# First version of a hand-synchronised graph-attention layer with residual and layer norm, covering projection, score preparation, the masked matmul loop and the epilogue

A Trainium2 kernel in raw Bass, reviewed for correctness before it was run.

## The reference

~~~python
import numpy as np
import jax
import jax.numpy as jnp
def _softmax(x, axis=-1):
    return jax.nn.softmax(x, axis=axis)
def _gelu(x):
    return jax.nn.gelu(x, approximate=True)
def _silu(x):
    return jax.nn.silu(x)
def _sigmoid(x):
    return jax.nn.sigmoid(x)
def _layernorm(x, axis=-1, eps=1e-05):
    m = jnp.mean(x, axis=axis, keepdims=True)
    v = jnp.var(x, axis=axis, keepdims=True)
    return (x - m) / jnp.sqrt(v + eps)
def _scatter_add(tgt, idx, src, axis=0):
    return tgt.at[idx].add(src)
def _segment_sum(src, seg, n):
    return jax.ops.segment_sum(src, seg, n)
kernel_name = 'mk_adj_resnorm_d1_adj_r2_269e8a'
def setup_inputs(seed: int=0):
    np.random.seed(seed)
    _w = jnp.asarray
    def _rec_inputs():
        import jax
        import jax.numpy as jnp
        _gk = jax.random.key(seed)
        x = -9.806e-05 + 1 * jax.random.normal(jax.random.fold_in(_gk, 1), (8192, 128), jnp.float32)
        _a = jax.random.bernoulli(jax.random.fold_in(_gk, 2), 0.000976562, (8192, 8192))
        _a = jnp.logical_or(_a, jnp.swapaxes(_a, -1, -2))
        _a = jnp.logical_or(_a, jnp.eye(8192, dtype=bool))
        _af = _a.astype(jnp.float32)
        adj = _af
        return (x, adj)
    x, adj = _rec_inputs()
    def _L0_gnn_setup():
        import jax, jax.numpy as jnp
        import numpy as np
        N, F_IN, HEADS, F_OUT = (2048, 128, 4, 32)
        DENSITY = 0.05
        key = jax.random.key(seed)
        k_x, k_adj, k_w, k_as, k_ad, k_b = jax.random.split(key, 6)
        x = jax.random.normal(k_x, (N, F_IN), dtype=jnp.float32)
        adj = (jax.random.uniform(k_adj, (N, N)) < DENSITY).astype(jnp.float32)
        adj = jnp.maximum(adj, jnp.eye(N, dtype=jnp.float32))
        weight = jax.random.normal(k_w, (HEADS * F_OUT, F_IN), dtype=jnp.float32) * 0.1
        att_src = jax.random.normal(k_as, (1, HEADS, F_OUT), dtype=jnp.float32) * 0.1
        att_dst = jax.random.normal(k_ad, (1, HEADS, F_OUT), dtype=jnp.float32) * 0.1
        bias = jax.random.normal(k_b, (HEADS * F_OUT,), dtype=jnp.float32) * 0.1
        return {'x': x, 'adj_matrix': adj, 'weight': weight, 'att_src': att_src, 'att_dst': att_dst, 'bias': bias}
    _L0_gnn_all = _L0_gnn_setup()
    _L0_gnn_in = {k: v for k, v in _L0_gnn_all.items() if k in ('weight', 'att_src', 'att_dst', 'bias')}
    del _L0_gnn_all
    return {'x': x, 'adj': adj, 'L0_gnn_weight': _L0_gnn_in['weight'], 'L0_gnn_att_src': _L0_gnn_in['att_src'], 'L0_gnn_att_dst': _L0_gnn_in['att_dst'], 'L0_gnn_bias': _L0_gnn_in['bias']}
def reference(x, adj, L0_gnn_weight, L0_gnn_att_src, L0_gnn_att_dst, L0_gnn_bias):
    import jax
    import jax.numpy as jnp
    def _L0_gnn_ref(x, adj_matrix, weight, att_src, att_dst, bias):
        import jax, jax.numpy as jnp
        import numpy as np
        N, F_IN, HEADS, F_OUT = (2048, 128, 4, 32)
        DENSITY = 0.05
        n = x.shape[0]
        heads = att_src.shape[1]
        f_out = weight.shape[0] // heads
        h_prime = (x @ weight.T).reshape(n, heads, f_out)
        alpha_src = jnp.sum(h_prime * att_src, axis=-1)
        alpha_dst = jnp.sum(h_prime * att_dst, axis=-1)
        C = alpha_src[None, :, :] + alpha_dst[:, None, :]
        adj_t = adj_matrix.T[..., None]
        tau = adj_t * jnp.exp(jnp.maximum(0.2 * C, C))
        tau_sum = jnp.sum(tau, axis=1, keepdims=True)
        att_weights = tau / tau_sum
        z = jnp.einsum('mnh,nhf->mhf', adj_t * att_weights, h_prime)
        return z.reshape(n, heads * f_out) + bias
    x = _layernorm(x + _L0_gnn_ref(x, adj, L0_gnn_weight, L0_gnn_att_src, L0_gnn_att_dst, L0_gnn_bias), axis=-1)
    return x
_drawn_inputs = setup_inputs
def setup_inputs(seed=0):
    import zlib
    import numpy as np
    out = dict(_drawn_inputs(seed))
    spreads = {}
    factors = {}
    for name, (base, spread) in spreads.items():
        noise = np.random.default_rng([zlib.crc32(name.encode()), seed]).standard_normal(out[name].shape)
        drawn = base * np.exp(spread * noise) if base else spread * noise
        out[name] = jnp.asarray(drawn.astype(out[name].dtype))
    for name, factor in factors.items():
        out[name] = (out[name] * factor).astype(out[name].dtype)
    return out
~~~

## The kernel

A first version; none has passed the check yet.

The kernel computes dense-adjacency GAT attention, residual and layer norm without forming per-edge exponentials. It splits exp(leaky_relu(s+d)) into a positive and a negative branch, chosen by a 0/1 fp8 mask that is ANDed with the adjacency. Source features scaled by exp(s) and exp(0.2s) are held as fp16 hi/lo pairs, and TensorE accumulates numerators and denominators together in PSUM. ScalarE and VectorE build masks into a ring of four slots, GpSimd loads the adjacency with a cast and runs the epilogue, and the score and residual loads are double-buffered by chunk.

~~~python
from contextlib import ExitStack
import concourse.bass as bass
from concourse import mybir
P = 128
F32 = mybir.dt.float32
FP16 = mybir.dt.float16
FP8 = mybir.dt.float8e4
U16 = mybir.dt.uint16
ALU = mybir.AluOpType
ACT = mybir.ActivationFunctionType
AX_X = mybir.AxisListType.X
EPS = 1e-5
SLOPE = 0.2
LO = 2.0 ** 11
HI_SCALE = 2.0 ** 8
STEEP = 2.0 ** 64
def gat_kernel(nc, x, xT, adj, weight, weightT, att_src, att_dst, bias, out):
    N, F = x.shape
    H, FO = att_src.shape[1], att_src.shape[2]
    assert F == P and H * FO == P and H == 4
    NT = N // P
    G = 4
    NG = NT // G
    MB = 4
    MC = MB * P
    NCH = N // MC
    W = FO + 1
    VA = 4 * W
    VQ = 2 * W
    RING = 4
    SPLIT = 2
    XB = 8
    NXB = NT // XB
    NQ = 4
    QT = NT // NQ
    assert QT * H * W == MB * H * VA
    scratch = nc.dram_tensor("dst_scores_dram", (NT, H, P), F32, kind="Internal").ap()
    with ExitStack() as ctx:
        def sb(name, shape, dt):
            return ctx.enter_context(nc.sbuf_tensor(name, shape, dt))
        def sem(name):
            return ctx.enter_context(nc.semaphore(name))
        psum = ctx.enter_context(nc.psum_tensor("psum", [P, 2 * MB, 512], F32))
        vals_am = sb("vals_am", [P, NT, H, VA], FP16)
        vals_a = sb("vals_a", [P, NT, H, VQ], FP16)
        masks_raw = sb("masks_raw", [P, RING * H * G * MC // 4], F32)
        masks = masks_raw[:].bitcast(FP8).rearrange("p (r h t m) -> p r h t m", r=RING, h=H, t=G)
        masks16 = masks_raw[:].bitcast(U16).rearrange("p (r h x) -> p r h x", r=RING, h=H)
        feat = masks_raw[:].rearrange("p (t h f) -> p t h f", t=NT, h=H)
        adj8 = sb("adj8", [P, RING, G, MC], FP8)
        adj16 = adj8[:].rearrange("p r t m -> p r (t m)").bitcast(U16)
        drow = sb("drow", [P, 2, MB, H, P], F32)
        xt_sb = sb("xt_sb", [P, 2, XB * P], F32)
        x_res = sb("x_res", [P, 2, MB, F], F32)
        stage_raw = sb("stage_raw", [P, MB * H * VA], F32)
        parts = stage_raw[:].rearrange("p (g s k w) -> p g s k w", g=MB * H, s=2, k=2)
        q_tmp = sb("q_tmp", [P, QT * H * W], F32)
        comb = q_tmp[:, 0:MB * H * VA // 2]
        tot = q_tmp[:, MB * H * VA // 2:MB * H * (VA // 2 + W)].rearrange(
            "p (x w) -> p x w", w=W)
        y = sb("y", [P, MB, F], F32)
        y_out = sb("y_out", [P, MB, F], F32)
        w_nat = sb("w_nat", [P, F], F32)
        w_ext = sb("w_ext", [P, F + 2 * H], F32)
        att_diag = sb("att_diag", [P, 2 * H], F32)
        bias_b = sb("bias_b", [P, F], F32)
        ident = sb("ident", [P, P], F32)
        s_col = sb("s_col", [P, NT, H], F32)
        d_col = sb("d_col", [P, NT, H], F32)
        d_tr = sb("d_tr", [P, 2, P], F32)
        s_max1 = sb("s_max1", [P, H], F32)
        s_max = sb("s_max", [P, H], F32)
        s_neg = sb("s_neg", [P, NT, H], F32)
        s_steep = sb("s_steep", [P, NT, H], F32)
        s_shift = sb("s_shift", [P, NT, H], F32)
        d_shift = sb("d_shift", [P, NT, H], F32)
        p_exp = sb("p_exp", [P, NT, H], F32)
        q_exp = sb("q_exp", [P, NT, H], F32)
        ab_arg = sb("ab_arg", [P, NT, H, 2], F32)
        ab = sb("ab", [P, NT, H, 2], F32)
        den_inv = sb("den_inv", [P, MB * H, 1], F32)
        bn = sb("bn", [P, MB, 6], F32)
        mv = sb("mv", [P, MB, 2], F32)
        rstd = sb("rstd", [P, MB, 1], F32)
        half = sb("half", [P, MB, 1], F32)
        params_loaded = sem("params_loaded")
        att_zeroed = sem("att_zeroed")
        att_loaded = sem("att_loaded")
        xt_loaded = [sem(f"xt_loaded{i}") for i in range(2)]
        ident_zeroed = sem("ident_zeroed")
        ident_ready = sem("ident_ready")
        att_proj = sem("att_proj")
        w_ext_ready = sem("w_ext_ready")
        projected = sem("projected")
        feat_copied = sem("feat_copied")
        scores_copied = sem("scores_copied")
        d_transposed = sem("d_transposed")
        d_tr_ready = sem("d_tr_ready")
        d_stored = sem("d_stored")
        dve_step = sem("dve_step")
        max1_ready = sem("max1_ready")
        max_ready = sem("max_ready")
        exp_args = sem("exp_args")
        exps_ready = sem("exps_ready")
        products = sem("products")
        his_ready = sem("his_ready")
        los_ready = sem("los_ready")
        vals_ready = sem("vals_ready")
        drow_loaded = [sem(f"drow_loaded{i}") for i in range(2)]
        xres_loaded = [sem(f"xres_loaded{i}") for i in range(2)]
        adj_loaded = [sem(f"adj_loaded{i}") for i in range(RING)]
        slot_free = sem("slot_free")
        act_masks = sem("act_masks")
        dve_masks = sem("dve_masks")
        masks_ready = sem("masks_ready")
        block_done = sem("block_done")
        block_free = sem("block_free")
        pool_step = sem("pool_step")
        den_ready = sem("den_ready")
        den_inverted = sem("den_inverted")
        y_ready = sem("y_ready")
        bn_done = sem("bn_done")
        mv_ready = sem("mv_ready")
        out_ready = sem("out_ready")
        out_stored = sem("out_stored")
        xT_b = xT.rearrange("f (b n) -> b f n", b=NXB)
        adj_g = adj.rearrange("(g t p) m -> g p t m", g=NG, t=G)
        x_c = x.rearrange("(c j p) f -> c p j f", c=NCH, j=MB)
        out_c = out.rearrange("(c j p) f -> c p j f", c=NCH, j=MB)
        drow_c = scratch.rearrange("(c j) h p -> c (j h p)", c=NCH)
        block = ctx.enter_context(nc.Block())
        @block.sync
        def _(sp):
            sp.dma_start(w_nat[:], weight).then_inc(params_loaded, 16)
            sp.dma_start(w_ext[:, 0:F], weightT).then_inc(params_loaded, 16)
            sp.dma_start(bias_b[:], bias.rearrange("(a f) -> a f", a=1).to_broadcast([P, F])).then_inc(
                params_loaded, 16)
            sp.wait_ge(att_zeroed, 1)
            for k, att in enumerate((att_src, att_dst)):
                for h in range(H):
                    sp.dma_start(att_diag[h * FO:(h + 1) * FO, k * H + h:k * H + h + 1],
                                 att[0, h, :].rearrange("(f a) -> f a", a=1)).then_inc(att_loaded, 16)
            for b in range(NXB):
                if b >= 2:
                    sp.wait_ge(projected, b - 1)
                sp.dma_start(xt_sb[:, b % 2, :], xT_b[b]).then_inc(xt_loaded[b % 2], 16)
            sp.wait_ge(d_tr_ready, 1)
            sp.dma_start(scratch.rearrange("(k t) h p -> (t h) k p", k=2), d_tr[:]).then_inc(d_stored, 16)
            sp.wait_ge(d_stored, 16)
            def load_scores(c, k):
                sp.dma_start(drow[:, k].rearrange("p j h m -> p (j h m)"),
                             drow_c[bass.ds(c, 1), :].to_broadcast([P, MB * H * P])).then_inc(drow_loaded[k], 16)
            def load_x(c, k):
                sp.dma_start(x_res[:, k], x_c[bass.ds(c, 1)].rearrange("a p j f -> p (a j) f")).then_inc(
                    xres_loaded[k], 16)
            def store_chunk(c):
                sp.wait_ge(out_ready, c + 1)
                sp.dma_start(out_c[bass.ds(c, 1)].rearrange("a p j f -> p (a j) f"), y_out[:]).then_inc(
                    out_stored, 16)
            for k in range(2):
                load_scores(k, k)
                load_x(k, k)
            with sp.Fori(0, NCH // 2 - 1) as i:
                for k in range(2):
                    sp.wait_ge(act_masks, NG * (2 * i + k + 1))
                    sp.wait_ge(dve_masks, NG * (2 * i + k + 1))
                    load_scores(2 * i + k + 2, k)
                    store_chunk(2 * i + k)
                    load_x(2 * i + k + 2, k)
            store_chunk(NCH - 2)
            store_chunk(NCH - 1)
            sp.wait_ge(out_stored, 16 * NCH)
        @block.gpsimd
        def _(pool):
            nc.gpsimd.memset(ident[:], 0.0).then_inc(ident_zeroed, 1)
            pool.wait_ge(ident_zeroed, 1)
            nc.gpsimd.affine_select(out=ident[:], in_=ident[:], compare_op=ALU.not_equal, fill=1.0, base=0,
                                    pattern=[[-1, P]], channel_multiplier=1).then_inc(ident_ready, 1)
            nc.gpsimd.memset(half[:], -0.5).then_inc(pool_step, 1)
            def load_adj(c, g):
                pool.wait_ge(slot_free, NG * c + g + 1)
                pool.dma_start(adj8[:, g % RING],
                               adj_g[g][:, :, bass.ts(c, MC)]).then_inc(adj_loaded[g % RING], 16)
            def bank_pairs(ap):
                return ap.rearrange("p g s k w -> p (g s) k w")
            STEPS = 7
            def combine(c):
                n = 1 + STEPS * c
                pool.wait_ge(block_free, MB * (c + 2))
                pv = bank_pairs(parts)
                cv = comb.rearrange("p (x w) -> p x w", w=W)
                nc.gpsimd.tensor_scalar(pv[:, :, 1, :], pv[:, :, 1, :], 1.0 / LO, None, ALU.mult).then_inc(pool_step, 1)
                pool.wait_ge(pool_step, n + 1)
                nc.gpsimd.tensor_tensor(cv, pv[:, :, 0, :], pv[:, :, 1, :], ALU.add).then_inc(pool_step, 1)
                pool.wait_ge(pool_step, n + 2)
            def total(c):
                n = 1 + STEPS * c
                cv = comb.rearrange("p (x w) -> p x w", w=W)
                abv = ab[:, bass.ts(c, MB)].rearrange("p j h s -> p (j h s)").unsqueeze(2)
                nc.gpsimd.tensor_tensor(cv, cv, abv.to_broadcast([P, 2 * MB * H, W]), ALU.mult).then_inc(pool_step, 1)
                pool.wait_ge(pool_step, n + 3)
                c2 = comb.rearrange("p (x s w) -> p x s w", s=2, w=W)
                nc.gpsimd.tensor_tensor(tot, c2[:, :, 0], c2[:, :, 1], ALU.add).then_inc(den_ready, 1)
            def normalise(c, first=False):
                n = 6 + STEPS * c
                pool.wait_ge(mv_ready, c + 1)
                nc.gpsimd.tensor_scalar(rstd[:], mv[:, :, 1:2], EPS, None, ALU.add).then_inc(pool_step, 1)
                pool.wait_ge(pool_step, n + 1)
                nc.gpsimd.tensor_tensor(rstd[:], rstd[:], half[:], ALU.pow).then_inc(pool_step, 1)
                pool.wait_ge(pool_step, n + 2)
                if not first:
                    pool.wait_ge(out_stored, 16 * c)
                for j in range(MB):
                    last = nc.gpsimd.tensor_scalar(y_out[:, j], y[:, j], mv[:, j, 0:1], rstd[:, j],
                                                   ALU.subtract, ALU.mult)
                last.then_inc(out_ready, 1)
            def residual(c, k, loads):
                n = 4 + STEPS * c
                pool.wait_ge(xres_loaded[k], 16 * loads)
                xv = x_res[:, k]
                nc.gpsimd.tensor_tensor(xv, xv, bias_b[:].unsqueeze(1).to_broadcast([P, MB, F]), ALU.add).then_inc(
                    pool_step, 1)
                pool.wait_ge(den_inverted, c + 1)
                yv = y[:].rearrange("p j (h f) -> p (j h) f", h=H)
                nc.gpsimd.tensor_tensor(yv, tot[:, :, 0:FO], den_inv[:].to_broadcast([P, MB * H, FO]),
                                        ALU.mult).then_inc(pool_step, 1)
                pool.wait_ge(pool_step, n + 2)
                nc.gpsimd.tensor_tensor(y[:], y[:], xv, ALU.add).then_inc(y_ready, 1)
            def chunk(c, k, tail, loads):
                for g in range(NG):
                    load_adj(c, g)
                    if tail:
                        e = c - 1
                        if g == 6:
                            combine(e)
                        if g == 7:
                            total(e)
                        if g == 8:
                            residual(e, 1 - k, loads)
                        if g == 11:
                            normalise(e, first=tail == "first")
            pool.wait_ge(max1_ready, 1)
            nc.gpsimd.partition_all_reduce(s_max[:], s_max1[:], P, bass.bass_isa.ReduceOp.max).then_inc(max_ready, 1)
            pool.wait_ge(params_loaded, 48)
            chunk(0, 0, False, 0)
            chunk(1, 1, "first", 1)
            with pool.Fori(1, NCH // 2) as i:
                chunk(2 * i, 0, True, i)
                chunk(2 * i + 1, 1, True, i + 1)
            combine(NCH - 1)
            total(NCH - 1)
            residual(NCH - 1, 1, NCH // 2)
            normalise(NCH - 1)
        @block.scalar
        def _(act):
            for b in range(NXB):
                act.wait_ge(projected, b + 1)
                src = psum[:, MB * (b % 2):MB * (b % 2 + 1), 0:2 * (F + 2 * H)].rearrange(
                    "p a (t f) -> p a t f", t=2)[:, :, :, 0:F]
                dst = feat[:, b * XB:(b + 1) * XB].rearrange("p (a t) h f -> p a t (h f)", t=2)
                nc.scalar.activation(dst, src, ACT.Copy).then_inc(feat_copied, 1)
            act.wait_ge(exp_args, 1)
            nc.scalar.activation(p_exp[:], s_shift[:], ACT.Exp)
            nc.scalar.activation(q_exp[:], s_shift[:], ACT.Exp, scale=SLOPE)
            nc.scalar.activation(ab[:], ab_arg[:], ACT.Exp).then_inc(exps_ready, 1)
            for q in range(NQ):
                va = vals_am[:, q * QT:(q + 1) * QT].rearrange("p t h w -> p (t h) w")
                vq = vals_a[:, q * QT:(q + 1) * QT].rearrange("p t h w -> p (t h) w")
                pt = stage_raw[:].rearrange("p (x w) -> p x w", w=W)
                qt = q_tmp[:].rearrange("p (x w) -> p x w", w=W)
                act.wait_ge(products, 2 * q + 1)
                nc.scalar.activation(va[:, :, 0:W], pt, ACT.Copy, scale=1.0 / LO).then_inc(his_ready, 1)
                act.wait_ge(products, 2 * q + 2)
                nc.scalar.activation(vq[:, :, 0:W], qt, ACT.Copy, scale=1.0 / LO).then_inc(his_ready, 1)
                nc.scalar.activation(va[:, :, 2 * W:3 * W], qt, ACT.Copy, scale=-1.0 / LO)
                act.wait_ge(los_ready, 2 * q + 2)
                nc.scalar.activation(va[:, :, 3 * W:4 * W], vq[:, :, W:2 * W], ACT.Copy, scale=-1.0).then_inc(
                    vals_ready, 1)
            act.wait_ge(los_ready, 2 * NQ)
            def compare(c, k, g):
                act.wait_ge(slot_free, NG * c + g + 1)
                for h in range(SPLIT):
                    for t in range(G):
                        n = g * G + t
                        last = nc.scalar.activation(
                            masks[:, g % RING, h, t, :].rearrange("p (j m) -> p j m", j=MB), drow[:, k, :, h, :],
                            ACT.Sigmoid, scale=STEEP, bias=s_steep[:, n, h:h + 1], saturate=False)
                last.then_inc(act_masks, 1)
            def copy_out(c, first=False):
                for j in range(MB):
                    if j < MB - 1:
                        act.wait_ge(block_done, (MB - 1) * c + j + 1)
                    else:
                        act.wait_ge(slot_free, RING + NG * (c + 1))
                    if j == 0 and not first:
                        act.wait_ge(den_ready, c)
                    nc.scalar.activation(
                        stage_raw[:, j * H * VA:(j + 1) * H * VA].rearrange("p (a w) -> p a w", a=2),
                        psum[:, 2 * j:2 * j + 2, 0:2 * VA], ACT.Copy).then_inc(block_free, 1)
            def chunk(c, k, loads, tail):
                act.wait_ge(drow_loaded[k], 16 * loads)
                for g in range(NG):
                    compare(c, k, g)
                    if g == 2 and tail:
                        copy_out(c - 1, first=tail == "first")
            chunk(0, 0, 1, False)
            chunk(1, 1, 1, "first")
            with act.Fori(1, NCH // 2) as i:
                chunk(2 * i, 0, i + 1, True)
                chunk(2 * i + 1, 1, i + 1, True)
            copy_out(NCH - 1)
        @block.vector
        def _(dve):
            steps = [0]
            def link(ins):
                steps[0] += 1
                ins.then_inc(dve_step, 1)
                dve.wait_ge(dve_step, steps[0])
            nc.vector.memset(att_diag[:], 0.0).then_inc(att_zeroed, 1)
            dve.wait_ge(params_loaded, 48)
            dve.wait_ge(att_proj, 1)
            nc.vector.tensor_copy(w_ext[:, F:F + 2 * H], psum[:, 2 * MB - 1, 0:2 * H]).then_inc(w_ext_ready, 1)
            for b in range(NXB):
                dve.wait_ge(projected, b + 1)
                src = psum[:, MB * (b % 2):MB * (b % 2 + 1), 0:2 * (F + 2 * H)].rearrange(
                    "p a (t f) -> p a t f", t=2)
                for k, col in enumerate((s_col, d_col)):
                    dst = col[:, b * XB:(b + 1) * XB].rearrange("p (a t) h -> p a t h", t=2)
                    last = nc.vector.tensor_copy(dst, src[:, :, :, F + k * H:F + (k + 1) * H])
                last.then_inc(scores_copied, 1)
            dve.wait_ge(scores_copied, NXB)
            nc.vector.tensor_reduce(s_max1[:], s_col[:].rearrange("p t h -> p h t"), AX_X, ALU.max).then_inc(
                max1_ready, 1)
            nc.vector.tensor_scalar(s_neg[:], s_col[:], -1.0, None, ALU.mult)
            link(nc.vector.tensor_scalar(s_steep[:], s_col[:], STEEP, None, ALU.mult))
            dve.wait_ge(d_transposed, 1)
            nc.vector.tensor_copy(d_tr[:], psum[:, 0, 0:2 * P].rearrange("p (k m) -> p k m", k=2)).then_inc(
                d_tr_ready, 1)
            dve.wait_ge(max_ready, 1)
            sm = s_max[:].unsqueeze(1).to_broadcast([P, NT, H])
            nc.vector.tensor_tensor(s_shift[:], s_col[:], sm, ALU.subtract)
            link(nc.vector.tensor_tensor(d_shift[:], d_col[:], sm, ALU.add))
            nc.vector.tensor_scalar(ab_arg[:, :, :, 0], d_shift[:], 1.0 - SLOPE, 0.0, ALU.mult, ALU.min)
            nc.vector.tensor_scalar(ab_arg[:, :, :, 1], d_shift[:], SLOPE - 1.0, 0.0, ALU.mult, ALU.min).then_inc(
                exp_args, 1)
            dve.wait_ge(exps_ready, 1)
            nc.vector.tensor_scalar(p_exp[:], p_exp[:], HI_SCALE * LO, None, ALU.mult)
            link(nc.vector.tensor_scalar(q_exp[:], q_exp[:], HI_SCALE * LO, None, ALU.mult))
            dve.wait_ge(feat_copied, NXB)
            for q in range(NQ):
                tiles = slice(q * QT, (q + 1) * QT)
                va = vals_am[:, tiles].rearrange("p t h w -> p (t h) w")
                vq = vals_a[:, tiles].rearrange("p t h w -> p (t h) w")
                hv = feat[:, tiles].rearrange("p t h f -> p (t h) f")
                pt = stage_raw[:].rearrange("p (x w) -> p x w", w=W)
                qt = q_tmp[:].rearrange("p (x w) -> p x w", w=W)
                if q:
                    dve.wait_ge(vals_ready, q)
                    dve.wait_ge(los_ready, 2 * q)
                for tmp, e in ((pt, p_exp), (qt, q_exp)):
                    ev = e[:, tiles].rearrange("p t h -> p (t h)").unsqueeze(2)
                    nc.vector.tensor_tensor(tmp[:, :, 0:FO], hv, ev.to_broadcast([P, QT * H, FO]), ALU.mult)
                    nc.vector.tensor_copy(tmp[:, :, FO:W], ev).then_inc(products, 1)
                for r, (tmp, v) in enumerate(((pt, va), (qt, vq))):
                    dve.wait_ge(his_ready, 2 * q + r + 1)
                    dve.wait_ge(products, 2 * q + r + 1)
                    nc.vector.scalar_tensor_tensor(out=v[:, :, W:2 * W], in0=v[:, :, 0:W], scalar=-LO, in1=tmp,
                                                   op0=ALU.mult, op1=ALU.add).then_inc(los_ready, 1)
            dve.wait_ge(los_ready, 2 * NQ)
            def masks_of(c, k, g):
                r = g % RING
                dve.wait_ge(slot_free, NG * c + g + 1)
                for h in range(SPLIT, H):
                    for t in range(G):
                        n = g * G + t
                        last = nc.vector.tensor_scalar(
                            masks[:, r, h, t, :].rearrange("p (j m) -> p j m", j=MB), drow[:, k, :, h, :],
                            s_neg[:, n, h:h + 1], None, ALU.is_gt, saturate=False)
                last.then_inc(dve_masks, 1)
            def and_adj(c, g, loads):
                r = g % RING
                dve.wait_ge(adj_loaded[r], 16 * loads)
                for lo, hi, done in ((0, SPLIT, act_masks), (SPLIT, H, dve_masks)):
                    dve.wait_ge(done, NG * c + g + 1)
                    m = masks16[:, r, lo:hi]
                    a = adj16[:, r].unsqueeze(1).to_broadcast([P, hi - lo, G * MC // 2])
                    nc.vector.tensor_tensor(m, m, a, ALU.bitwise_and).then_inc(masks_ready, 1)
            def invert(c):
                dve.wait_ge(den_ready, c + 1)
                nc.vector.reciprocal(den_inv[:], tot[:, :, FO:W]).then_inc(den_inverted, 1)
            def stats(c):
                dve.wait_ge(y_ready, c + 1)
                for j in range(MB):
                    last = nc.vector.bn_stats(bn[:, j], y[:, j])
                last.then_inc(bn_done, 1)
                dve.wait_ge(bn_done, c + 1)
                for j in range(MB):
                    last = nc.vector.bn_aggr(mv[:, j], bn[:, j])
                last.then_inc(mv_ready, 1)
            def chunk(c, k, loads, tail):
                dve.wait_ge(drow_loaded[k], 16 * loads)
                for g in range(NG):
                    masks_of(c, k, g)
                    and_adj(c, g, (NG // RING) * c + g // RING + 1)
                    if tail and g == 8:
                        invert(c - 1)
                    if tail and g == 10:
                        stats(c - 1)
            chunk(0, 0, 1, False)
            chunk(1, 1, 1, "first")
            with dve.Fori(1, NCH // 2) as i:
                chunk(2 * i, 0, i + 1, True)
                chunk(2 * i + 1, 1, i + 1, True)
            invert(NCH - 1)
            stats(NCH - 1)
        @block.tensor
        def _(pe):
            pe.sem_inc(slot_free, RING)
            pe.wait_ge(params_loaded, 48)
            pe.wait_ge(att_loaded, 16 * 2 * H)
            nc.tensor.matmul(psum[:, 2 * MB - 1, 0:2 * H], w_nat[:], att_diag[:], start=True, stop=True).then_inc(
                att_proj, 1)
            pe.wait_ge(w_ext_ready, 1)
            for b in range(NXB):
                pe.wait_ge(xt_loaded[b % 2], 16 * (b // 2 + 1))
                if b >= 2:
                    pe.wait_ge(feat_copied, b - 1)
                    pe.wait_ge(scores_copied, b - 1)
                for i in range(XB):
                    o = (i % 2) * (F + 2 * H)
                    last = nc.tensor.matmul(psum[:, MB * (b % 2) + i // 2, o:o + F + 2 * H],
                                            xt_sb[:, b % 2, i * P:(i + 1) * P], w_ext[:], start=True, stop=True,
                                            skip_group_check=True)
                last.then_inc(projected, 1)
            pe.wait_ge(ident_ready, 1)
            pe.wait_ge(feat_copied, NXB)
            pe.wait_ge(scores_copied, NXB)
            for k in range(2):
                last = nc.tensor.matmul(psum[:, 0, k * P:(k + 1) * P],
                                        d_col[:, k * NT // 2:(k + 1) * NT // 2].rearrange("p t h -> p (t h)"),
                                        ident[:], start=True, stop=True, skip_group_check=True)
            last.then_inc(d_transposed, 1)
            pe.wait_ge(d_tr_ready, 1)
            pe.sem_inc(block_free, MB)
            with pe.Fori(0, NCH) as c:
                for g in range(NG):
                    r = g % RING
                    pe.wait_ge(masks_ready, 2 * (NG * c + g + 1))
                    if g % (NG // NQ) == 0:
                        pe.wait_ge(vals_ready, g // (NG // NQ) + 1)
                    for j in range(MB):
                        if g == 0:
                            pe.wait_ge(block_free, MB * c + j + 1)
                        js = slice(j * P, (j + 1) * P)
                        for t in range(G):
                            n = g * G + t
                            first, final = n == 0, n == NT - 1
                            for h in range(H):
                                o = (h % 2) * VA
                                nc.tensor.matmul(psum[:, 2 * j + h // 2, o:o + VA], masks[:, r, h, t, js],
                                                 vals_am[:, n, h, :], start=first and h % 2 == 0, stop=False,
                                                 skip_group_check=True)
                            for a in range(2):
                                o = psum[:, 2 * j + a, 0:2 * VA].rearrange("p (h w) -> p h w", h=2)[:, :, VQ:VA]
                                last = nc.tensor.matmul(o, adj8[:, r, t, js], vals_a[:, n, 2 * a:2 * a + 2, :],
                                                        start=False, stop=final, skip_group_check=True)
                        if g == NG - 1 and j < MB - 1:
                            last.then_inc(block_done, 1)
                    last.then_inc(slot_free, 1)
    return nc
_INS = ['x', 'xT', 'adj', 'L0_gnn_weight', 'weightT', 'L0_gnn_att_src', 'L0_gnn_att_dst', 'L0_gnn_bias']
def kernel(**inputs):
    import numpy as _np
    import concourse.bacc as _bacc
    from concourse import mybir as _mybir
    from concourse.bass_utils import run_bass_kernel_spmd as _run
    laid = {k: _np.asarray(v) for k, v in inputs.items()}
    laid['xT'] = laid['x'].T
    laid['weightT'] = laid['L0_gnn_weight'].T
    nc = _bacc.Bacc("TRN2", target_bir_lowering=False, num_devices=1)
    arrays, args = {}, []
    for name in _INS:
        a = _np.ascontiguousarray(laid[name])
        arrays[f"in_{name}_dram"] = a
        args.append(nc.dram_tensor(f"in_{name}_dram", a.shape, _mybir.dt.from_np(a.dtype), kind="ExternalInput").ap())
    out = nc.dram_tensor("out_dram", laid['x'].shape, _mybir.dt.float32, kind="ExternalOutput").ap()
    gat_kernel(nc, *args, out)
    r = _run(nc, [arrays], core_ids=[0])
    return r.results[0]["out_dram"]
~~~

## The check

The check is the build for the chip, then a run in the instruction-level simulator with its race detector on. The run must end, and the outputs must be finite and agree with the reference within bounds. The ways it can end:

A. it passes
B. a data race: two accesses to the same memory (SBUF, PSUM or DRAM) that nothing orders, a PSUM bank conflict among them
C. a semaphore race: a wait that different increments can meet, or an increment or clear that is not ordered with a wait and can change what the wait sees
D. deadlock or hang: instructions wait on each other for ever, whether the build finds the cycle, the simulator stops, or the run times out
E. NaN or inf turns up in an output or on the way
F. wrong values: finite, but they differ from the reference by more than the check allows
G. a read of memory that was never written or still holds another tile's data, or an access out of bounds
H. the build refuses the kernel: no space, an operand or instruction that the hardware rules do not allow, or a check of the builder such as low-precision accumulation
I. the chip stops the program with an error

## The review, before the run

**Sizes.** N=8192 gives NT=64, NG=16, NCH=16, W=33, VA=132. SBUF adds up to about 207.7 KB per partition. The Trainium skill's SBUF page leaves about 208 KiB (212,992 B), so it fits narrowly. `psum` takes all eight banks.

**Mask ring.** Slot s=16c+g waits `slot_free` ≥ s+1. PE starts it at 4, so slot s−4 has been consumed. The adjacency load, ScalarE's `compare` and VectorE's `masks_of` all use this wait. PE waits `masks_ready` ≥ 2(s+1), which covers both ANDs. `adj_loaded[r]` ≥ 16(4c+g//4+1) is the right load. Safe.

**Main-loop PSUM.** `start=first and h % 2 == 0` clears each bank once. Odd heads then overwrite, and the `adj8` matmuls add on columns 66:132. ScalarE copies out after `block_done` 3c+j+1, or after `slot_free` 4+16(c+1) for j=3. PE reuses a bank pair after `block_free` 4c+j+1, seeded with 4. No engine shares a bank with PE unordered. PE's seed of `block_free` precedes every ScalarE increment.

**Pool counts.** `pool_step` begins at 1. Combine and total add 3, residual 2, normalise 2, which is `STEPS = 7`. Every wait equals the running total.

**Epilogue reuse.**
- `stage_raw` is protected by `den_ready` ≥ c.
- `tot` is protected by `den_inverted`, and `den_inv` by `den_ready`.
- `y` is protected by `mv_ready`.
- `y_out` is protected by `out_stored` ≥ 16c.
- `x_res` reloads after `out_ready`.
- `drow` reloads after both mask counts reach 16(c+1).

**Deadlock.** ScalarE's copy-out follows compare g=2, which needs only slot 16c−2 finished. VectorE's `invert` at g=8 needs Pool's total at g=7. Pool's residual follows `load_adj(c, 8)`, so VectorE can reach its inversion. Stats at g=10 precede normalise at g=11. No cycle found.

**Value phase.** `products`, `his_ready`, `los_ready` and `vals_ready` advance 2, 2, 2 and 1 per quarter, and the waits match. `feat` shares bytes with the masks. Both mask writers wait `los_ready` ≥ 8 first.

**Numerics.** `STEEP` = 2^64 turns the sigmoid into an exact step, and a tie gives 0.5, where the two branches agree. The hi/lo fp16 values peak near 1,500. The factors min(±0.8d, 0) are correct, and self-loops keep the denominator positive. The score-row layout (c, j, h, p) matches the transposed store.

**Build risk.** `saturate=False`, Pool `ALU.pow`, `partition_all_reduce` and register-valued waits depend on builder support that the listing cannot confirm.

**Least trusted: the projection read-out.** For each batch b, ScalarE runs `act.wait_ge(projected, b + 1)` and copies `psum[:, MB*(b%2):MB*(b%2+1), ...]`, columns 0:128 of each tile, to `feat`. VectorE runs `dve.wait_ge(projected, b + 1)` and reads the same four banks for columns 128:136.

Both engines are released by the same matmul. Inside the projection loops `feat_copied` and `scores_copied` hold back PE only, at batch b+2. Neither reader waits for the other.

ScalarE moves 1,024 elements per partition per batch, and VectorE issues two short reads in that window, so on an idle pair of engines they overlap. The columns are disjoint and both are reads, so there is no ordinary read/write hazard.

The Trainium skill's PSUM page says two engines on one bank and quadrant collide even when both only read and the columns differ. The colliding readers then mostly get wrong data. All 128 partitions are used, so every quadrant is shared. If the detector judges PSUM by bank, this is a bank conflict at b=0. If it reports only pairs containing a write, it passes.

A repair is for VectorE to wait `feat_copied` ≥ b+1 before its two copies, or for one engine to evacuate both parts.

**Chances.** A 0.34, B 0.44, C 0.03, D 0.03, E 0.01, F 0.03, G 0.02, H 0.09, I 0.01

Forecast: B

## The result

The version failed with a data race.

~~~text
PsumBankConflict: PSUM bank conflict (core 0): Activation READ(psum) and the earlier DVE READ(psum) both use PSUM bank 0, partitions 0-31, and nothing orders them: the earlier instruction is DVE instruction #4 and engine Activation is only synchronized with DVE instructions through #2. Two engines may not access one 2048-byte PSUM bank within the same 32-partition quadrant at the same time, reads included and whether or not their bytes overlap (here partitions 0-127 on DVE and 0-127 on Activation): the bank is one single-ported RAM per partition and the hardware does not arbitrate. On trn2 the NEFF runs to completion and NRT reports TRAINIUM_NC_ERROR_TYPE_PSUM_COLLISION (NRT_EXEC_COMPLETED_WITH_ERR, code 1004), a colliding read can return corrupted data and a colliding Activation or DVE write is mostly dropped; measured for every pairing of a PE write, an Activation read or write and a DVE read or write in one block, clean across quadrants and across banks. Order the two with a semaphore wait, or put them on different banks. (neuron-cc's scheduler fences such pairs, in a pass concourse does not run; Tile serializes the accesses to each PSUM bank.)
Prior Instruction I-1421 : DVE TensorCopy out=[dt.float32@d_col_set:[[256, 128], [1, 32]]] in=[dt.float32@psum_set+132:[[4096, 128], [512, 4], [136, 2], [1, 4]]]  update:S[scores_copied]++1
Current Instruction I-649 : ACT Activation wait:S[projected]>=1 out=[dt.float32@masks_raw_set:[[8192, 128], [1, 1024]]] in=[dt.float32@psum_set:[[4096, 128], [512, 4], [136, 2], [1, 128]], 0, 1, 0] func=ActivationFunctionType.Copy  update:S[feat_copied]++1
  F
~~~

## The repair

A later version passed the same check. Against the failing version:

~~~diff
--- before.py
+++ after.py
@@ -40,6 +40,7 @@
             return ctx.enter_context(nc.sbuf_tensor(name, shape, dt))
         def sem(name):
             return ctx.enter_context(nc.semaphore(name))
+        passed = {name: sem(f"passed_{name}") for name in ("act", "dve", "pe")}
         psum = ctx.enter_context(nc.psum_tensor("psum", [P, 2 * MB, 512], F32))
         vals_am = sb("vals_am", [P, NT, H, VA], FP16)
         vals_a = sb("vals_a", [P, NT, H, VQ], FP16)
@@ -180,7 +181,7 @@
             def load_adj(c, g):
                 pool.wait_ge(slot_free, NG * c + g + 1)
                 pool.dma_start(adj8[:, g % RING],
-                               adj_g[g][:, :, bass.ts(c, MC)]).then_inc(adj_loaded[g % RING], 16)
+                               adj_g[g][:, :, c * MC:(c + 1) * MC]).then_inc(adj_loaded[g % RING], 16)
             def bank_pairs(ap):
                 return ap.rearrange("p g s k w -> p (g s) k w")
             STEPS = 7
@@ -201,22 +202,23 @@
                 pool.wait_ge(pool_step, n + 3)
                 c2 = comb.rearrange("p (x s w) -> p x s w", s=2, w=W)
                 nc.gpsimd.tensor_tensor(tot, c2[:, :, 0], c2[:, :, 1], ALU.add).then_inc(den_ready, 1)
-            def normalise(c, first=False):
+            def normalise(c):
                 n = 6 + STEPS * c
                 pool.wait_ge(mv_ready, c + 1)
                 nc.gpsimd.tensor_scalar(rstd[:], mv[:, :, 1:2], EPS, None, ALU.add).then_inc(pool_step, 1)
                 pool.wait_ge(pool_step, n + 1)
                 nc.gpsimd.tensor_tensor(rstd[:], rstd[:], half[:], ALU.pow).then_inc(pool_step, 1)
                 pool.wait_ge(pool_step, n + 2)
-                if not first:
+                if c:
                     pool.wait_ge(out_stored, 16 * c)
                 for j in range(MB):
                     last = nc.gpsimd.tensor_scalar(y_out[:, j], y[:, j], mv[:, j, 0:1], rstd[:, j],
                                                    ALU.subtract, ALU.mult)
                 last.then_inc(out_ready, 1)
-            def residual(c, k, loads):
+            def residual(c):
                 n = 4 + STEPS * c
-                pool.wait_ge(xres_loaded[k], 16 * loads)
+                k = c % 2
+                pool.wait_ge(xres_loaded[k], 16 * (c // 2 + 1))
                 xv = x_res[:, k]
                 nc.gpsimd.tensor_tensor(xv, xv, bias_b[:].unsqueeze(1).to_broadcast([P, MB, F]), ALU.add).then_inc(
                     pool_step, 1)
@@ -226,30 +228,25 @@
                                         ALU.mult).then_inc(pool_step, 1)
                 pool.wait_ge(pool_step, n + 2)
                 nc.gpsimd.tensor_tensor(y[:], y[:], xv, ALU.add).then_inc(y_ready, 1)
-            def chunk(c, k, tail, loads):
+            def chunk(c):
                 for g in range(NG):
                     load_adj(c, g)
-                    if tail:
-                        e = c - 1
-                        if g == 6:
-                            combine(e)
-                        if g == 7:
-                            total(e)
-                        if g == 8:
-                            residual(e, 1 - k, loads)
-                        if g == 11:
-                            normalise(e, first=tail == "first")
+                    if c and g == 6:
+                        combine(c - 1)
+                    if c and g == 7:
+                        total(c - 1)
+                    if c and g == 8:
+                        residual(c - 1)
+                    if c and g == 11:
+                        normalise(c - 1)
             pool.wait_ge(max1_ready, 1)
             nc.gpsimd.partition_all_reduce(s_max[:], s_max1[:], P, bass.bass_isa.ReduceOp.max).then_inc(max_ready, 1)
             pool.wait_ge(params_loaded, 48)
-            chunk(0, 0, False, 0)
-            chunk(1, 1, "first", 1)
-            with pool.Fori(1, NCH // 2) as i:
-                chunk(2 * i, 0, True, i)
-                chunk(2 * i + 1, 1, True, i + 1)
+            for c in range(NCH):
+                chunk(c)
             combine(NCH - 1)
             total(NCH - 1)
-            residual(NCH - 1, 1, NCH // 2)
+            residual(NCH - 1)
             normalise(NCH - 1)
         @block.scalar
         def _(act):
@@ -279,6 +276,7 @@
             act.wait_ge(los_ready, 2 * NQ)
             def compare(c, k, g):
                 act.wait_ge(slot_free, NG * c + g + 1)
+                act.sem_inc(passed["act"], 1)
                 for h in range(SPLIT):
                     for t in range(G):
                         n = g * G + t
@@ -321,7 +319,7 @@
             dve.wait_ge(att_proj, 1)
             nc.vector.tensor_copy(w_ext[:, F:F + 2 * H], psum[:, 2 * MB - 1, 0:2 * H]).then_inc(w_ext_ready, 1)
             for b in range(NXB):
-                dve.wait_ge(projected, b + 1)
+                dve.wait_ge(feat_copied, b + 1)
                 src = psum[:, MB * (b % 2):MB * (b % 2 + 1), 0:2 * (F + 2 * H)].rearrange(
                     "p a (t f) -> p a t f", t=2)
                 for k, col in enumerate((s_col, d_col)):
@@ -370,6 +368,7 @@
             def masks_of(c, k, g):
                 r = g % RING
                 dve.wait_ge(slot_free, NG * c + g + 1)
+                dve.sem_inc(passed["dve"], 1)
                 for h in range(SPLIT, H):
                     for t in range(G):
                         n = g * G + t
@@ -394,6 +393,7 @@
                     last = nc.vector.bn_stats(bn[:, j], y[:, j])
                 last.then_inc(bn_done, 1)
                 dve.wait_ge(bn_done, c + 1)
+                dve.sem_inc(passed["dve"], 1)
                 for j in range(MB):
                     last = nc.vector.bn_aggr(mv[:, j], bn[:, j])
                 last.then_inc(mv_ready, 1)
@@ -446,11 +446,13 @@
                 for g in range(NG):
                     r = g % RING
                     pe.wait_ge(masks_ready, 2 * (NG * c + g + 1))
+                    pe.sem_inc(passed["pe"], 1)
                     if g % (NG // NQ) == 0:
                         pe.wait_ge(vals_ready, g // (NG // NQ) + 1)
                     for j in range(MB):
                         if g == 0:
                             pe.wait_ge(block_free, MB * c + j + 1)
+                            pe.sem_inc(passed["pe"], 1)
                         js = slice(j * P, (j + 1) * P)
                         for t in range(G):
                             n = g * G + t
~~~

## Which parts matter

Each of these was run through the same check:

- the repair without its part at lines 204 to 211 (from `def normalise(c, first=False):`) of the failing version: passed the check
- the repair without its part at lines 324 to 373 (from `dve.wait_ge(projected, b + 1)`) of the failing version: failed with a data race, as before
- the repair without its part at lines 397 to 454 (from `for j in range(MB):`) of the failing version: passed the check

## Why

The fault is in the projection phase, where two engines drain the same PSUM banks under the same wait. ScalarE's loop has `act.wait_ge(projected, b + 1)` and then copies columns 0:128 of each tile to `feat`. VectorE's loop has `dve.wait_ge(projected, b + 1)` and then makes two `tensor_copy` reads, columns 128:132 to `s_col` and 132:136 to `d_col`. Both use `psum[:, MB * (b % 2):MB * (b % 2 + 1), ...]`, so for b=0 both use banks 0 to 3 on all 128 partitions.

The message can be counted out. VectorE's engine instructions are:
- #1, the memset of `att_diag`;
- #2, the copy into `w_ext`;
- #3, the `s_col` copy of batch 0;
- #4, the `d_col` copy of batch 0.

The prior instruction reads `psum_set+132`, which is F + H, writes the start of `d_col` and increments `scores_copied`. That is #4. The current one waits `S[projected]>=1`, reads `psum_set` from offset 0 and moves 4·2·128 = 1024 elements per partition. That is ScalarE's batch 0.

ScalarE is "only synchronized with DVE instructions through #2". The chain is #2, then `w_ext_ready`, then PE's batch 0, then `projected`. PE's last matmul of the batch raises `projected` to 1 and releases both readers. Nothing puts #3 or #4 before or after the activation. Inside the projection loops `feat_copied` and `scores_copied` hold back only PE, from b=2 on; VectorE's own waits on them come after its loop. The columns are disjoint and both accesses are reads, but the rule goes by bank and quadrant.

The repair that matters is VectorE's wait, now `dve.wait_ge(feat_copied, b + 1)`. `feat_copied` is incremented by the ScalarE activation itself, so VectorE starts batch b only after ScalarE has finished it. The old condition stays implied, since that activation waited for `projected`.

The other direction is closed too. ScalarE's batch b+1 uses the other four banks. Its batch b+2 needs PE's batch b+2, which waits for `scores_copied` ≥ b+1. No cycle arises, because ScalarE waits for nothing from VectorE within the batch. This is real ordering and not a silenced check.

The runs of parts agree. The repair without the part that begins at this wait failed with a data race as before. That part also holds `dve.sem_inc(passed["dve"], 1)` in `masks_of`, and the run does not separate the two. The increment comes after the projection phase and the repair shows no wait on any `passed` semaphore, so by the code it cannot order this pair.

Without the rewrite of `normalise` the repair still passed. Without the part that holds the `passed` increments in `stats` and the PE loop it also passed. Each was removed alone, so neither is needed for this check while the other stays.

The unrolled Pool loop, the static slice in `load_adj`, the new `residual` signature and the increment in `compare` were not removed one by one. By the code none of them touches the projection banks. Together they did not prevent the race when the wait's part was missing.

The failing run shows one finding. Whether the failing version with the wait alone would pass, or would meet a second fault that one of those changes removes, is not settled (not run).

## On a chip

It can do harm on a chip: the Trainium skill's PSUM page reports that a ScalarE read against a VectorE read in one bank and quadrant raised `PSUM_COLLISION`, even at disjoint columns, and that colliding readers mostly got wrong data. If the reads collide here, wrong data could go into `feat`, `s_col` and `d_col`, and the run could end with status 1004; the page also reports wrong data without the error near the edge of the overlap. This rests on that page and the tool message; no run shown tells whether these particular reads overlap in time on silicon.

## The review in hindsight

The review was right in both letter and place. The deciding step was to set the two waits on `projected` side by side, see that "Both engines are released by the same matmul", and ask who waits on `feat_copied` and `scores_copied`. The answer, "Neither reader waits for the other", is what the tool reported, at the predicted b=0. The first repair it offered is the one the later version uses.

A weakness is the hedge "If it reports only pairs containing a write, it passes", with 0.34 left on A. The page it cited already counts read against read as a collision that raises an error, and the same section of the review says that such reads collide. The page does not state the detector's rule; the message does, with "reads included".

## What to carry to other kernels

When two engines evacuate different columns of the same PSUM bank and quadrant and nothing orders them, treat the pair as a conflict even if both only read: ordering goes by bank and 32-partition quadrant. A shared wait on the producer orders each reader after the matmul but not against the other reader. List every access to each bank, reads and writes, and find the semaphore that orders each pair from different engines. For two readers, check that one waits on the other's completion increment, directly or through another engine, and that bank reuse waits for both.
